# A change to a kernel

A Trainium2 kernel in raw Bass. Each change is traced through the code before it is run; then its result is given, and at the end why.

## The inputs

The reference program's inputs, by name, type and shape:

~~~text
L0_attn_x: float32 [2, 1024, 128]
L0_attn_Wq: float32 [128, 128]
L0_attn_Wk: float32 [128, 128]
L0_attn_Wv: float32 [128, 128]
L0_attn_Wo: float32 [128, 128]
L0_attn_Wd: float32 [1, 128]
L0_attn_bd: float32 [1]
L0_attn_out_scale: float32 [1]
L0_ffn_routers: float32 [4, 128, 16]
L0_ffn_W1: float32 [16, 128, 512]
L0_ffn_W2: float32 [16, 512, 128]
L1_attn_W_ctrl: float32 [128, 864]
L1_attn_b_ctrl: float32 [864]
L1_attn_W_block: float32 [64, 2, 2]
L1_attn_qconv_w: float32 [128, 4]
L1_attn_kconv_w: float32 [128, 4]
L1_attn_vconv_w: float32 [128, 4]
L1_attn_rms_m_w: float32 [8]
L1_attn_rms_v_w: float32 [128]
L1_attn_W_out: float32 [256, 128]
L1_attn_b_out: float32 [128]
L1_ffn_router_w: float32 [8, 128]
L1_ffn_router_b: float32 [8]
L1_ffn_expert_w: float32 [8, 128, 128]
L1_ffn_expert_b: float32 [8, 128]
~~~

## The kernel

This version passes the check below. Parts that the changes do not touch are left out, as marked.

~~~python
import math
import concourse.bass as bass
from concourse import mybir
from contextlib import ExitStack
F32 = mybir.dt.float32
BF16 = mybir.dt.bfloat16
I32 = mybir.dt.int32
ALU = mybir.AluOpType
ACT = mybir.ActivationFunctionType
AX_X = mybir.AxisListType.X
def build(nc, ins, out):
    x_in = ins["L0_attn_x"]
    B, S, D = x_in.shape
    P = 128
    N = B * S
    NT = N // P
# ... lines 17 to 23 left out
    G = 4
    NG = NT // G
# ... lines 26 to 30 left out
    E1 = ins["L1_ffn_expert_w"].shape[0]
    HD = ins["L1_attn_rms_m_w"].shape[0]
    H = D // HD
    K = ins["L1_attn_qconv_w"].shape[1]
    NCTRL = ins["L1_attn_W_ctrl"].shape[1]
    sizes = [D, D // 2, D, D, D, D, H, H, D]
    OFF = [sum(sizes[:n]) for n in range(len(sizes) + 1)]
    HS = 2
    HP = H // HS
    DP = D // HS
    CH = P // HS
    C = N // CH
    NC = S // C
    CB = 512 // C
    SB = 512 // DP
    XN = 2 * HD * HP * HD
    QR = 4
    JP = P // DP
# ... lines 49 to 54 stand in the diff
    VP = VC // 2
    ORDER = (0, 2, 1, 3)
    LAG = 3
    VQ = VP // 2
    VFINAL = 2
    VADD = VFINAL + 2 * (3 + B) + 1
# ... lines 61 to 65 left out
    HALVES_AT = {4: (0, 1), 6: (2, 3), 7: (4, 5), 8: (6, 7), 15: (14, 15), 20: (20, 21),
                 **{t: (t - 1,) for t in range(9, 15)}, **{t: (t,) for t in range(16, 20)}, **{t: (t + 1,) for t in range(21, C - 1)}}
# ... lines 68 to 72 left out
    VSTEPS = C - 12
    VPER = 3
    U_EV = 5 * NG + 3 * 2
    V_EV = U_EV + NG
    C_EV = V_EV + 2 * 2
    assert B * NC * HS == P and B * (D // 2) == P and OFF[-1] == NCTRL
# ... lines 79 to 82 left out
    with ExitStack() as ctx:
# ... lines 84 to 87 left out
        PS = ctx.enter_context(nc.psum_tensor("PS", [P, 8, 512], F32))
        W1s = sb("W1s", [P, E * FF])
        W2s = sb("W2s", [P, E * FC * D])
        xres = sb("xres", [P, NT, D])
        xrow = sb("xrow", [P, NT, XW])
        xcur = xrow[:, :, 0:D]
        xT = sb("xT", [P, N])
# ... lines 95 to 108 left out
        after = sb("after", [P, P])
# ... lines 110 to 148 left out
        wc = sb("wc", [P, NCTRL])
        ew_raw = sb("ew_raw", [P, E1, D])
        ewT = sb("ewT", [P, E1 * D])
        ebias = ew_raw[:, 0:G, :]
        rw1 = sb("rw1", [P, E1])
        rb1 = sb("rb1", [P, E1])
# ... lines 155 to 160 left out
        ogbias = sb("ogbias", [P, D])
# ... lines 162 to 165 left out
        wmrow16 = sb("wmrow16", [1, HS, HD, HP])
# ... lines 167 to 178 left out
        ones_row = sb("ones_row", [1, P])
        abraw = sb("abraw", [P, C, 2 * HP])
        ab = sb("ab", [P, C, 2 * HP])
        nstd = wraw[:, :, :].rearrange("p n d -> p (n d)").rearrange("p (n m) -> p n m", n=2)
        pred = ex[:, :, :].rearrange("p t e -> p (t e)")[:, 0:2 * HD * HP].rearrange("p (c h) -> p c h", h=HP)
# ... lines 184 to 192 left out
        lg1 = tcmpbuf[:, :].rearrange("p (n t e) -> p n t e", n=4, e=E1)
        sel = selbuf[:, :].rearrange("p (t e) -> p t e", t=NT)
        rev1 = rev[:, E - E1:E]
# ... lines 196 to 206 left out
        Mt = mpl.rearrange("p r i (t c) -> p r i t c", t=VL)
        Zt = zneg.rearrange("p r (t c) -> p r t c", t=VL)
        Kc = qT[:, :].rearrange("p (t h i) -> p t h i", t=C, h=HP)
        Qc = kT[:, :].rearrange("p (t h i) -> p t h i", t=C, h=HP)
        Vc = vtok[:, :, :].rearrange("p t d -> p (t d)").rearrange("p (t h i) -> p t h i", t=C, h=HP)
# ... lines 212 to 218 stand in the diff
        qeffT = u[4].rearrange("p (t c) -> p t c", t=C)
        olocT = swt[:, :, :].rearrange("p b (t c) -> p (b t) c", c=CH)
        PT = qT[:, 0:HD * CH].rearrange("p (i c) -> p i c", i=HD)
        QT = qT[:, HD * CH:2 * HD * CH].rearrange("p (j c) -> p j c", j=HD)
        QT0 = u[2][:, 0:HD * CH].rearrange("p (q m c) -> p q m c", q=HS, c=CH)
        Sall = kT[:, 0:HD * CH].rearrange("p (c j) -> p c j", j=HD)
        BD = u[3][:, U // 2:U // 2 + 2 * B * CG * DP].rearrange("p (n b c m) -> p n b c m", n=2, b=B, c=CG)
        BDS = u[3][:, 0:SR * B * CS * DP].rearrange("p (n b c m) -> p n b c m", n=SR, b=B, c=CS)
        gate = u[5].rearrange("p (t d) -> p t d", d=D)
# ... lines 228 to 231 left out
        scaled = u[6].rearrange("p (n e o) -> p n e o", n=2, e=E1)
# ... lines 233 to 238 left out
        selT = abraw[:, :, :].rearrange("p t h -> p (t h)")
        def part_rows(q):
            return slice(q * DP, (q + 1) * DP)
# ... lines 242 to 250 left out
        dve_seq = sem("dve_seq")
# ... lines 252 to 300 left out
        pa_ev = sem("pa_ev")
        pd_mm = sem("pd_mm")
        pd_ev = sem("pd_ev")
# ... lines 304 to 320 left out
        selT_ev = sem("selT_ev")
        x_new = sem("x_new")
# ... lines 323 to 325 left out
        rT_ev = sem("rT_ev")
        trans_mm = sem("trans_mm")
        trans_ev = sem("trans_ev")
        qt0_ready = sem("qt0_ready")
# ... lines 330 to 339 left out
        ysum_ev = sem("ysum_ev")
# ... lines 341 to 366 left out
        LD_L1 = 16 * (4 + 2 * 3 + 6 * B + HS * HD + 2 * HS + 3)
# ... lines 368 to 379 left out
        def _(sp):
            for g in range(NG):
                sp.dma_start(xres[:, g * G:(g + 1) * G, :], x_tiles[:, g * G:(g + 1) * G, :]).then_inc(ld_x[g], 16)
# ... lines 383 to 449 left out
            for t in range(G):
                sp.dma_start(ebias[32 * t:32 * t + E1, t, :], ins["L1_ffn_expert_b"][:, :]).then_inc(ld_ebias, 16)
            out_tiles = out.rearrange("b (t p) d -> p (b t) d", p=P)
            for n, g in enumerate(ORDER):
                sp.wait_ge(x3_ready, n + 1)
                sp.dma_start(out_tiles[:, g * G:(g + 1) * G, :], xres[:, g * G:(g + 1) * G, :]).then_inc(st_out, 16)
            sp.wait_ge(st_out, 16 * NG)
        @block.gpsimd
        def _(pool):
            seq = [0]
            def step(ins_):
                seq[0] += 1
                ins_.then_inc(pool_seq, 1)
                pool.wait_ge(pool_seq, seq[0])
# ... lines 464 to 512 left out
            pool.memset(ones_row[:, :], 1.0).then_inc(consts1, 1)
# ... lines 514 to 582 left out
            for n in range(4):
# ... lines 584 to 590 left out
                pool.wait_ge(pa_ev, U_EV)
                step(pool.tensor_tensor(mpl[:, r, i, :], mpl[:, r, i, :], (u0p, u1p)[r], ALU.mult))
            pool.wait_ge(pa_ev, C_EV)
            pool.wait_ge(unit_ready, 2)
            for t in range(C):
                pool.wait_ge(x_new, 2 * (t + 1))
# ... lines 597 to 622 left out
            pool.wait_ge(r_ready, C)
# ... lines 624 to 627 left out
            def result_base(n):
                tt = slice(ORDER[n] * G, (ORDER[n] + 1) * G)
                pool.wait_ge(vp_ev, n + 1)
                pool.wait_ge(ysum_ev, NG)
# ... lines 632 to 634 left out
                pool.tensor_tensor(xres[:, tt, :], xres[:, tt, :], vproj[:, tt, :], ALU.add).then_inc(xg_ready, 1)
# ... lines 636 to 648 left out
        def _(dve):
            seq = [0]
            def step(ins_):
                seq[0] += 1
                ins_.then_inc(dve_seq, 1)
                dve.wait_ge(dve_seq, seq[0])
            def mark(ins_):
                seq[0] += 1
                ins_.then_inc(dve_seq, 1)
                return seq[0]
            def norm_mean(n, g):
# ... lines 660 to 668 left out
                dve.tensor_tensor(xcur[:, tt, :], xres[:, tt, :], stat[:, 0, tt].unsqueeze(2).to_broadcast([P, G, D]),
                                  ALU.subtract).then_inc(centred, 1)
# ... lines 671 to 694 left out
            def route(l):
                ne = E + 1 if l == 0 else E
                for g in range(NG):
# ... lines 698 to 703 left out
                    dve.tensor_tensor(sh[:, tt, :], lg[:, :, 0:E], mx[:, tt].unsqueeze(2).to_broadcast([P, G, E]),
                                      ALU.subtract).then_inc(shifted, 1)
# ... lines 706 to 717 left out
                dve.wait_ge(dve_seq, rounded)
                count = mark(dve.tensor_scalar(ecnt[:, 0, :], ecnt[:, 0, :], ROUND * P, 1.0 / P, ALU.subtract, ALU.mult))
                dve.wait_ge(dve_seq, summed)
                mark(dve.reciprocal(xrow[:, :, D + 1], esum[:, :]))
                dve.wait_ge(dve_seq, count)
                step(dve.tensor_tensor_scan(ecnt[:, 1, :], one_e[:, :], ecnt[:, 0, :], 0.0, ALU.mult, ALU.add))
                step(dve.tensor_tensor(ecnt[:, 2, :], ecnt[:, 1, :], ecnt[:, 0, :], ALU.subtract))
                step(dve.scalar_tensor_tensor(out=rt[:, :, :],
                                              in0=ecnt[:, 2, :].unsqueeze(1).to_broadcast([P, NT, E]), scalar=float(P),
# ... lines 727 to 729 left out
                with nc.allow_low_precision(reason="whole numbers, one of them not zero"):
                    dve.tensor_reduce(pos[:, :], rt[:, :, :], AX_X, ALU.add).then_inc(pos_ready, 1)
                step(dve.tensor_tensor(tcmp[:, :, :], ecnt[:, 1, :].unsqueeze(1).to_broadcast([P, NS, E]),
                                       tix[:, :].unsqueeze(2).to_broadcast([P, NS, E]), ALU.is_le))
                step(dve.tensor_reduce(texp[:, 0, :], tcmp[:, :, :], AX_X, ALU.add))
                dve.tensor_scalar(tile_w[:, :], texp[:, 0, :], float(E - 1), float(FF), ALU.min, ALU.mult).then_inc(te_ready, 1)
                dve.wait_ge(te_ready, l + 1)
            def attention(b):
                for j in reversed(range(TB)):
# ... lines 739 to 745 left out
                    bank = 2 * (n % 2)
                    for h in range(0, w, 512):
                        e = min(w, h + 512)
                        o = dve.scalar_tensor_tensor(out=swt[:, n % 2, h:e], in0=PS[:, bank + h // 512, 0:e - h],
# ... lines 750 to 755 left out
                for g in range(TB // G):
                    dve.wait_ge(proj_mm, b * (TB // G) + g + 1)
                    tt = slice(b * TB + g * G, b * TB + (g + 1) * G)
                    dve.scalar_tensor_tensor(out=xres[:, tt, :], in0=PS[:, 6 + g, :].rearrange("p (t d) -> p t d", t=G),
                                             scalar=oscale[:, 0:1], in1=xres[:, tt, :],
                                             op0=ALU.mult, op1=ALU.add).then_inc(attn_added, 1)
            def prepare():
                dve.wait_ge(ld_l1, LD_L1)
                dve.wait_ge(consts1, 1)
                for n in range(2):
                    dve.wait_ge(pd_mm, n + 1)
                    dve.tensor_copy(ewT[:, n * 512:(n + 1) * 512], PS[:, 6 + n, :]).then_inc(pd_ev, 1)
                for q in range(HS):
                    dve.tensor_copy(wmrow16[:, q, :, :], wmrow[:, :].unsqueeze(2).to_broadcast([1, HD, HP])).then_inc(diag_ready, 1)
                step(dve.tensor_scalar(nwblk[:, :], wblk[:, :], -1.0, None, ALU.mult))
                dve.tensor_scalar(wo_v[:, :], wo_v[:, :], wvcol[:, 0:1], None, ALU.mult).then_inc(diag_ready, 1)
                dve.wait_ge(pd_mm, 3)
                dve.tensor_copy(wmcol[:, :], PS[:, 6, 0:1]).then_inc(pd_ev, 1)
                dve.wait_ge(pd_ev, 3)
                dve.wait_ge(diag_ready, HS + 1)
# ... lines 776 to 797 left out
            for l in range(L):
# ... lines 799 to 807 left out
                elif l == B + 1:
# ... lines 809 to 821 left out
            job = [3]
            def bank():
                dve.wait_ge(pd_mm, job[0] + 1)
                job[0] += 1
                return PS[:, 6 + (job[0] - 1) % 2, :]
            def conv(n):
                o = post[n].rearrange("p (b t) -> p b t", b=B)
                if n:
                    dve.wait_ge(tap_ready, n)
                    parts = [slice(0, B)]
                else:
                    dve.wait_ge(pads, 1)
                    parts = [slice(b, b + 1) for b in range(B)]
                for b in parts:
                    if n == 0:
                        dve.wait_ge(pa_ev, NG // B * b.stop)
# ... lines 838 to 847 left out
            def unit(n, dst):
# ... lines 849 to 851 left out
                dve.tensor_tensor(v, v, nstd[:, n, :].unsqueeze(2).to_broadcast([P, C * HP, HD]), ALU.mult).then_inc(unit_ready, 1)
                dve.wait_ge(unit_ready, n + 1)
            conv(0)
            dve.wait_ge(pa_ev, 2 * NG + 2)
            step(dve.tensor_scalar(kp, angp, 1.0 / TWO_PI, ROUND, ALU.mult, ALU.add))
            step(dve.tensor_scalar(kp, kp, ROUND, None, ALU.subtract))
# ... lines 858 to 861 left out
            dve.tensor_tensor(abraw[:, :, :], bank().rearrange("p (t h) -> p t h", t=C),
                              abbias[:, :].unsqueeze(1).to_broadcast([P, C, 2 * HP]), ALU.add).then_inc(pd_ev, 1)
            dve.wait_ge(pd_ev, job[0])
# ... lines 865 to 869 left out
                step(dve.tensor_scalar(cos_part[n], cosp, w if r else a, None, ALU.mult))
                dve.scalar_tensor_tensor(out=mpl[:, r, i, :], in0=sinp, scalar=a if r else nwblk[:, 2 * i + 1:2 * i + 2],
                                         in1=cos_part[n], op0=ALU.mult, op1=ALU.add).then_inc(prod_ready, 1)
            unit(0, Kc)
            unit(1, Qc)
# ... lines 875 to 890 stand in the diff
                dve.wait_ge(sh1, 1)
            def choose2():
                step(dve.scalar_tensor_tensor(out=lg1[:, 3, :, :], in0=lg1[:, 1, :, :], scalar=0.0,
                                              in1=rev1.unsqueeze(1).to_broadcast([P, NT, E1]),
                                              op0=ALU.is_ge, op1=ALU.mult))
                step(dve.tensor_reduce(first[:, :], lg1[:, 3, :, :], AX_X, ALU.max))
                step(dve.tensor_tensor(lg1[:, 0, :, :], lg1[:, 3, :, :], first[:, :].unsqueeze(2).to_broadcast([P, NT, E1]),
                                       ALU.is_equal))
                dve.wait_ge(ex1, 1)
                step(dve.tensor_reduce(esum[:, :], lg1[:, 2, :, :], AX_X, ALU.add))
                step(dve.reciprocal(wprob[:, :], esum[:, :]))
                dve.tensor_tensor(sel[:, :, 0:E1], lg1[:, 0, :, :], wprob[:, :].unsqueeze(2).to_broadcast([P, NT, E1]),
# ... lines 903 to 931 stand in the diff
                    choose2()
                elif t in SUM_AT:
                    expert_sum(SUM_AT.index(t))
                dve.wait_ge(dve_seq, outer_t)
# ... lines 936 to 951 stand in the diff
                    dve.wait_ge(vec_done, 1)
                t4 = sinp.rearrange("p (t c) -> p t c", t=VL)
                if n in (0, 2):
                    i = n // 2
                    step(dve.tensor_tensor(t4, Mt[:, r, i, :, :], y0[:, i, :].unsqueeze(1).to_broadcast([P, VL, VC]), ALU.mult))
                elif n == 1:
                    step(dve.tensor_tensor(Zt[:, r, :, :], Zt[:, r, :, :], t4, ALU.add))
                else:
                    b = n - 3
                    rows = slice(b * P // B, (b + 1) * P // B)
                    dve.tensor_tensor(vT[r * P // 2:(r + 1) * P // 2, b, :].rearrange("p (c t) -> p t c", t=VL),
                                      Zt[rows, r, :, :], t4[rows, :, :], ALU.add).then_inc(v_ready, 1)
                    if b == B - 1:
# ... lines 965 to 971 stand in the diff
                                  PT[:, :, b * NC:b * NC + CG].rearrange("p i c -> p c i").unsqueeze(3).to_broadcast([P, CG, HD, HP]),
                                  headin[:, :].unsqueeze(1).unsqueeze(1).to_broadcast([P, CG, HD, HP]),
                                  ALU.mult).then_inc(bd_first, 1)
            dve.wait_ge(trans_ev, 5)
            dve.wait_ge(s0_ready, 1)
            for b in range(B):
                dve.tensor_copy(Sall[:, b * NC + 1, :], QT[:, :, b * NC]).then_inc(s_ready[b], 1)
            def reads(n):
                half = ORDER[n]
                dve.wait_ge(corr_mm, B * (NC // 2 if half % 2 == 0 else NC))
                src = PS[:, half, :].rearrange("p (c t) -> p c t", t=C)
                cc = slice(half * (CH // NG), (half + 1) * (CH // NG))
                dve.tensor_tensor(oT[:, half * 512:(half + 1) * 512].rearrange("p (c t) -> p c t", t=C), src,
# ... lines 985 to 990 left out
            def normed(n):
# ... lines 992 to 994 left out
                cols = slice(half * 512, (half + 1) * 512)
                dve.scalar_tensor_tensor(out=mT[:, cols], in0=oT[:, cols], scalar=wmcol[:, 0:1], in1=PS[:, half, :],
                                         op0=ALU.mult, op1=ALU.mult).then_inc(m_ready, 1)
            def result(n):
                half = ORDER[n]
                tt = slice(half * G, (half + 1) * G)
                dve.wait_ge(out_mm, n + 1)
                dve.wait_ge(xg_ready, n + 1)
                step(dve.tensor_tensor(xcur[:, tt, :], PS[:, half, :].rearrange("p (t d) -> p t d", t=G), gate[:, tt, :], ALU.mult))
                dve.tensor_tensor(xres[:, tt, :], xres[:, tt, :], xcur[:, tt, :], ALU.add).then_inc(x3_ready, 1)
            for c in range(1, NC - 1):
# ... lines 1006 to 1011 left out
                elif VFINAL <= c < VADD - 1:
                    vec_final(c - VFINAL)
                elif c == VADD:
                    dve.wait_ge(vsq_ready, 2 * B)
                    dve.tensor_tensor(vsq[:, 0, :], vsq[:, 0, :], vsq[:, 1, :], ALU.add).then_inc(vadd_ready, 1)
                elif c == VINV:
                    dve.wait_ge(vstd_ready, 1)
                    dve.reciprocal(vinv[:, :], mx[:, :]).then_inc(vinv_ready, 1)
                for n in range(2):
                    if c == READS_AT + n:
                        reads(n)
                    elif c == LEN_AT + n:
                        lengths(n)
                    elif c == TURN_AT + n:
# ... lines 1026 to 1028 left out
            for b in range(B):
                dve.wait_ge(s_ready[b], NC - 1)
                c0 = b * NC + g * CS
                dve.tensor_tensor(BDS[:, g % SR, b, :, :].rearrange("p c (j h) -> p (c j) h", h=HP),
                                  Sall[:, c0:c0 + CS, :].rearrange("p c j -> p (c j)").unsqueeze(2).to_broadcast([P, CS * HD, HP]),
                                  headin[:, :].unsqueeze(1).to_broadcast([P, CS * HD, HP]),
# ... lines 1035 to 1046 left out
        def _(act):
            def norm_squares(n, g):
                act.wait_ge(centred, n * NG + g + 1)
                act.activation(xT[:, g * 512:(g + 1) * 512].rearrange("p (t d) -> p t d", t=G),
                               xcur[:, g * G:(g + 1) * G, :], ACT.Square).then_inc(squared, 1)
            def norm_roots(n, g):
                tt = slice(g * G, (g + 1) * G)
                act.wait_ge(ln_var, n * NG + g + 1)
                act.activation(stat[:, 2, tt], stat[:, 1, tt], ACT.Sqrt).then_inc(ln_std, 1)
            def tokens_T(l, g):
                act.wait_ge(xt_tr, l * NG + g + 1)
                act.activation(xT[:, g * 512:(g + 1) * 512], PS[:, g % 2, :], ACT.Copy).then_inc(xt_ready, 1)
# ... lines 1059 to 1063 left out
            def qkv():
                for n in range(3 * NG):
                    act.wait_ge(qkv_mm, n + 1)
                    bank = PS[:, 5 + n % 3, :]
# ... lines 1068 to 1072 left out
                    act.activation(dst, bank, ACT.Copy).then_inc(qkv_ready, 1)
            def attention(b):
# ... lines 1075 to 1082 left out
                for h in range(S // 512):
                    if b:
                        act.wait_ge(proj_mm, b * (TB // G))
                    act.activation(retT[:, h * 512:(h + 1) * 512], PS[:, 4 + h, :], ACT.Copy).then_inc(ret_ev, 1)
            def tile_act(l, i, c):
# ... lines 1088 to 1094 left out
                if c >= 2:
# ... lines 1096 to 1100 left out
                    act.activation(yring[:, r, :], PS[:, 4 + c % 2, 0:D], ACT.Copy,
# ... lines 1102 to 1123 left out
            job = [0]
            def bank():
                act.wait_ge(pa_mm, job[0] + 1)
                job[0] += 1
                return PS[:, 2 + (job[0] - 1) % 4, :]
            def plane(n, dst, func):
                by_chunk = dst.rearrange("p (t c) -> p c t", t=VL)
                for h in range(S // 512):
                    act.activation(by_chunk[:, h * 512 // VL:(h + 1) * 512 // VL, :], bank().rearrange("p (c t) -> p c t", t=VL),
                                   func, bias=pbias[:, n:n + 1]).then_inc(pa_ev, 1)
            def ctrl(n, g):
                b, a = g // (S // 512), K - 1 + g % (S // 512) * 512
                act.activation(pre[:, n, b, a:a + 512], bank(), ACT.Identity, bias=cbias[:, n:n + 1]).then_inc(pa_ev, 1)
            def first_tap(n):
                act.wait_ge(pads, 1)
                act.activation(post[n].rearrange("p (b t) -> p b t", b=B), pre[:, n, :, 0:S], ACT.Copy,
# ... lines 1140 to 1143 left out
            def chunked(n, dst):
                for g in range(NG):
                    o = bank()
                    act.activation(squares_of[n][:, g * 512:(g + 1) * 512], o, ACT.Square).then_inc(sq_ready, 1)
                    act.activation(dst[:, g * SB:(g + 1) * SB, :, :].rearrange("p t h i -> p (t h i)"), o, ACT.Copy).then_inc(pa_ev, 1)
# ... lines 1149 to 1162 left out
            for n in range(1, 3):
# ... lines 1164 to 1167 left out
                act.wait_ge(pa_ev, job[0])
# ... lines 1169 to 1173 left out
            chunked(0, Kc)
# ... lines 1175 to 1179 left out
            act.wait_ge(pd_ev, 4)
# ... lines 1181 to 1183 left out
            for g in range(NG):
                act.activation(Vc[:, g * SB:(g + 1) * SB, :, :].rearrange("p t h i -> p (t h i)"), bank(), ACT.Copy).then_inc(pa_ev, 1)
            def decayed(t):
                for h in range(HP):
                    o = act.activation(aX[:, :, h, :], X[t % 2][:, :, h, :],
                                       ACT.Copy, scale=ab[:, t, h:h + 1])
# ... lines 1190 to 1192 left out
            decayed(0)
            plane(2, zneg[:, 0, :], ACT.Silu)
            plane(3, zneg[:, 1, :], ACT.Silu)
            def reads_evac(g):
                if g == 0:
# ... lines 1198 to 1204 stand in the diff
                o.then_inc(rT_ev, 1)
            def expert_scale(n):
                t = n // 2
                if t >= 2:
                    act.wait_ge(ysum_mm, t - 1)
                act.wait_ge(y1_mm, t + 1)
                act.wait_ge(sel_ready, 1)
                for e in range(n % 2 * (E1 // 2), (n % 2 + 1) * (E1 // 2)):
                    o = act.activation(scaled[:, t % 2, e, :], PS[:, 4 + e // 4, e % 4 * D:(e % 4 + 1) * D], ACT.Copy,
                                       scale=sel[:, t, e:e + 1])
                if n % 2:
                    o.then_inc(y1_ev, 1)
            for t in range(C):
                if t:
                    act.wait_ge(x_new, 2 * t)
                    decayed(t)
                if t % G == 2 and t > G:
                    reads_evac(t // G - 1)
# ... lines 1223 to 1229 stand in the diff
                    act.activation(lg1[:, 2, :, :], lg1[:, 1, :, :], ACT.Exp).then_inc(ex1, 1)
                for n in HALVES_AT.get(t, ()):
# ... lines 1232 to 1241 stand in the diff
            act.activation(QT.rearrange("p (m j) c -> p j m c", j=JP), PS[:, 0, :].rearrange("p (j m c) -> p j m c", j=JP, c=CH),
                           ACT.Copy).then_inc(trans_ev, 1)
            act.wait_ge(trans_ev, 5)
            PTb = PT.rearrange("p i (b c) -> p b c i", b=B)
            def vec_proj(half):
# ... lines 1247 to 1249 left out
                for t in range(g * G, (g + 1) * G):
                    o = act.activation(vproj[:, t, :], PS[:, 6 + half % 2, t % G * D:(t % G + 1) * D],
                                       ACT.Copy, scale=vinv[:, t:t + 1])
# ... lines 1253 to 1263 left out
            def spread(n):
                half = ORDER[n]
                act.wait_ge(oinv_ready, n + 1)
                act.activation(oinvx[:, half * 512:(half + 1) * 512].rearrange("p (n j h) -> p n j h", j=HD, h=HP),
                               oinv[:, half * G * H:(half + 1) * G * H].rearrange("p (n h) -> p n h", h=HP)
                               .unsqueeze(2).to_broadcast([P, G * HS, HD, HP]), ACT.Copy).then_inc(oinvx_ready, 1)
            def blocks(g):
# ... lines 1271 to 1273 left out
                for h in range(HP):
                    o = act.activation(BD[:, g % 2, :, :, h::HP], PTb[:, :, g * CG:(g + 1) * CG, :],
                                       ACT.Copy, scale=headin[:, h:h + 1])
# ... lines 1277 to 1283 left out
            reads_evac(C // G - 1)
# ... lines 1285 to 1311 left out
        def _(pe):
# ... lines 1313 to 1322 left out
            def logits(l, g):
# ... lines 1324 to 1328 left out
                for n in range(G):
                    t = g * G + n
                    m = pe.matmul(PS[:, LOGIT_BANKS[g], n * ne:(n + 1) * ne], xT[:, t * P:(t + 1) * P], rhs, start=True, stop=True)
                m.then_inc(logits_mm, 1)
            def ranks(l, g):
# ... lines 1334 to 1337 left out
                for t in tiles:
                    if t < NT - 1:
                        later = PS[:, 3, (t + 1) * E:NT * E].rearrange("p (t e) -> p t e", e=E)
                        pe.matmul(later, ones_bf[:, :], hot[:, t:t + 1, :].to_broadcast([P, NT - 1 - t, E]),
# ... lines 1342 to 1346 left out
            def qkv():
                pe.wait_ge(w_ready, 1)
                for n in range(3 * NG):
                    if n >= 3:
                        pe.wait_ge(qkv_ready, n - 2)
                    bank = PS[:, 5 + n % 3, :]
                    g = n % NG
                    if n < 2 * NG:
                        m = pe.matmul(bank, wT[:, n // NG, :], xT[:, g * 512:(g + 1) * 512], start=True, stop=True)
                    else:
                        for t in range(G):
                            m = pe.matmul(bank[:, t * P:(t + 1) * P], xT[:, (g * G + t) * P:(g * G + t + 1) * P],
# ... lines 1359 to 1396 left out
            def prepare():
                pe.wait_ge(ld_l1, LD_L1)
                pe.wait_ge(pos_ready, B + 2)
                for n in range(2):
                    for e in range(4):
                        m = pe.transpose(PS[:, 6 + n, e * D:(e + 1) * D], ew_raw[:, n * 4 + e, :], ident[:, :])
                    m.then_inc(pd_mm, 1)
                pe.wait_ge(diag_ready, HS)
                pe.wait_ge(pd_ev, 1)
                pe.matmul(PS[:, 6, 0:1], wmrow16[0:1, :, :, :].rearrange("p q i h -> p (q i h)"), ident[0:1, 0:1],
                          start=True, stop=True).then_inc(pd_mm, 1)
                pe.wait_ge(pd_ev, 3)
# ... lines 1409 to 1433 left out
            for l in range(L):
# ... lines 1435 to 1451 left out
                elif l == B + 1:
# ... lines 1453 to 1460 left out
            pe.wait_ge(diag_ready, HS + 1)
            aj, dj = [0], [3]
            def abank():
                n = aj[0]
                aj[0] += 1
                if n >= 4:
                    pe.wait_ge(pa_ev, n - 3)
                return PS[:, 2 + n % 4, :]
            def dbank():
                n = dj[0]
                dj[0] += 1
                pe.wait_ge(pd_ev, n - 1)
                return PS[:, 6 + n % 2, :]
            def plane(first_col, stride):
                for h in range(S // 512):
                    o = abank()
                    for b in range(B):
                        m = pe.matmul(o[b * 64:(b + 1) * 64, :], wc[:, first_col:first_col + 63 * stride + 1:stride],
                                      xT[:, b * S + h * 512:b * S + (h + 1) * 512], start=True, stop=True)
                    m.then_inc(pa_mm, 1)
            def ctrl(part, g):
                pe.matmul(abank(), wc[:, OFF[part]:OFF[part + 1]], xT[:, g * 512:(g + 1) * 512],
                          start=True, stop=True).then_inc(pa_mm, 1)
            def by_step(v, t):
                return v.rearrange("p (c t) -> p t c", t=C)[:, t, :]
            def chunks(n):
                pe.wait_ge(post_ready, n + 1)
                for g in range(NG):
                    o = abank()
                    for t in range(SB):
                        v = by_step(post[n], g * SB + t)
                        pe.transpose(o[part_rows(0), t * DP:(t + 1) * DP], v[part_rows(0), :], ident[part_rows(0), part_rows(0)])
                        for q in range(1, HS):
                            m = pe.matmul(o[part_rows(q), t * DP:(t + 1) * DP], v[part_rows(q), :],
                                          ident[part_rows(q), part_rows(q)], start=True, stop=True)
# ... lines 1496 to 1502 left out
            for part in (3, 5):
                if part == 5:
                    plane(OFF[1], 1)
                for g in range(NG):
                    ctrl(part, g)
            o = dbank()
            w_ab = wc[:, OFF[6]:OFF[8]].rearrange("p (n q h) -> p q n h", n=2, q=HS)
            for t in range(C):
                for q in range(HS):
                    m = pe.matmul(o[part_rows(q), t * 2 * HP:(t + 1) * 2 * HP], by_step(xT[:, :], t), w_ab[:, q, :, :],
                                  start=True, stop=True)
            m.then_inc(pd_mm, 1)
            chunks(0)
            chunks(1)
            plane(OFF[0], 2)
            plane(OFF[0] + 1, 2)
# ... lines 1519 to 1525 stand in the diff
            pe.wait_ge(pa_ev, C_EV)
            def experts(t):
                if t:
                    pe.wait_ge(y1_ev, t)
                for n in range(E1 * D // 512):
                    m = pe.matmul(PS[:, 4 + n, :], xT[:, t * P:(t + 1) * P], ewT[:, n * 512:(n + 1) * 512],
                                  start=True, stop=True)
                m.then_inc(y1_mm, 1)
            def expert_sum(t):
                pe.wait_ge(y1_ev, t + 1)
                g, n = t // G, t % G
# ... lines 1537 to 1562 stand in the diff
                for q in range(HS):
                    for j in range(JP):
                        cols = slice(j * 512 // JP, (j + 1) * 512 // JP)
                        o = pe.matmul(PS[part_rows(q), 0, cols], perm[:, j * DP:(j + 1) * DP],
                                      QT0[:, q, :, :].rearrange("p m c -> p (m c)"), start=True, stop=True)
# ... lines 1568 to 1578 stand in the diff
                    m.then_inc(rT_mm, 1)
            experts(0)
# ... lines 1581 to 1589 stand in the diff
                    if t:
# ... lines 1591 to 1599 stand in the diff
                    experts(EXPERTS_AT[t])
                if t in SUMS_AT:
                    expert_sum(SUMS_AT[t])
                if t:
                    reads(t - 1)
            transitions()
            def correct(b, c):
                g = c // CS
                if c == 0 and b == 0:
                    pe.wait_ge(rT_ev, C // G)
# ... lines 1610 to 1615 left out
                for q in range(HS):
                    m = pe.matmul(PS[part_rows(q), ch // CB, (ch % CB) * C:(ch % CB + 1) * C], BDS[part_rows(q), g % SR, b, c % CS, :],
                                  qeffT[part_rows(q), :, ch], start=True, stop=True)
                m.then_inc(corr_mm, 1)
            def vec_squares(tiles):
                pe.wait_ge(vadd_ready, 1)
                pe.wait_ge(ysum_ev, NG)
# ... lines 1623 to 1660 left out
            reads(C - 1, range(0, HD // 2))
            pe.wait_ge(trans_ev, 5)
            for c in range(1, NC - 1):
                if c == 1:
                    pe.wait_ge(bd_first, B)
                elif c % CG == 0:
                    pe.wait_ge(bd_ready, c // CG)
                for b in range(B):
                    pe.wait_ge(s_ready[b], c)
                    for q in range(HS):
                        m = pe.matmul(PS[part_rows(q), 4 + b, 0:HD], BD[part_rows(q), (c // CG) % 2, b, c % CG, :],
                                      Sall[part_rows(q), b * NC + c, :], start=True, stop=True)
# ... lines 1673 to 1675 left out
                if c == 1:
                    reads(C - 1, range(HD // 2, HD))
# ... lines 1678 to 1682 left out
                for n in range(2):
                    if c == READS_AT + 1 + n:
                        mean_squares(n)
                    elif c == TURN_AT - 1 + n:
# ... lines 1687 to 1723 left out
~~~

## The check

Each version is built for the chip and then run in the instruction-level simulator with its race detector on. The run must end, and the outputs must be finite and agree with the reference within bounds. A version can fail by a data race, a semaphore race, a deadlock, NaN or inf, wrong values, a read of memory that it has not written, or a refusal by the build. The simulator fills memory that was never written with NaN and refuses most reads of bytes that still belong to an earlier tile.

## Change 1, to the kernel above

~~~diff
--- before.py
+++ after.py
@@ -49,6 +49,8 @@
     CG = 4
     LOGIT_BANKS = (2, 5, 6, 7)
     CS, SR = 2, 4
+    KB = 4
+    READ_BANKS = 2
     NCS = NC // CS
     VL = 16
     VC = S // VL
@@ -212,7 +214,10 @@
         bKc = wdec[:, :, :].rearrange("p b (t h i) -> p (b t) h i", h=HP, i=HD)
         xcur_f = xrow[:, :, :].rearrange("p t d -> p (t d)")[:, 0:XN]
         X = [v.rearrange("p (c h i) -> p c h i", h=HP, i=HD) for v in (xcur_f, u[0][:, 0:XN])]
-        tmp = u[1][:, 0:XN].rearrange("p (c h i) -> p c h i", h=HP, i=HD)
+        prodT = u[1][:, 0:XN // 2].rearrange("p (c h i) -> p c h i", h=HP, i=HD)
+        prodR = u[0][:, XN:XN + HD * HP * (HD + 1)].rearrange("p (c h i) -> p c h i", h=HP, i=HD + 1)
+        outer = [PS[:, 2 + n, :].rearrange("p (c h i) -> p c h i", h=HP, i=HD) for n in range(2)]
+        keys = PS[:, 7, :].rearrange("p (n t h i) -> p n t h i", n=2, t=KB, h=HP)
         aX = u[2][:, 0:XN].rearrange("p (c h i) -> p c h i", h=HP, i=HD)
         qX = [v.rearrange("p (c h i) -> p c h i", h=HP, i=HD)
               for v in (u[3][:, 0:XN], u[3][:, XN:2 * XN], u[1][:, XN:2 * XN], u[2][:, XN:2 * XN])]
@@ -875,16 +880,17 @@
             dve.wait_ge(xstate0, 1)
             dve.wait_ge(bk_ready, 1)
             dve.wait_ge(pa_ev, V_EV)
-            SUM_AT = [(C // NT * G) * (g + 1) + 4 for g in range(NG - 1)]
+            SUM_AT = [10, 17, 24]
             def expert_sum(g):
                 tt = slice(g * G, (g + 1) * G)
                 dve.wait_ge(ysum_mm, (g + 1) * G)
-                dve.tensor_tensor(xres[:, tt, :], xres[:, tt, :], PS[:, 6 + g % 2, :].rearrange("p (t d) -> p t d", t=G),
+                dve.tensor_tensor(xres[:, tt, :], xres[:, tt, :], PS[:, 6, :].rearrange("p (t d) -> p t d", t=G),
                                   ALU.add).then_inc(ysum_ev, 1)
             def route2():
-                dve.tensor_tensor(lg1[:, 0, :, :], bank()[:, 0:NT * E1].rearrange("p (t e) -> p t e", t=NT),
+                dve.wait_ge(pd_mm, 5)
+                dve.tensor_tensor(lg1[:, 0, :, :], PS[:, 1, 0:NT * E1].rearrange("p (t e) -> p t e", t=NT),
                               rb1[:, :].unsqueeze(1).to_broadcast([P, NT, E1]), ALU.add).then_inc(pd_ev, 1)
-                dve.wait_ge(pd_ev, job[0])
+                dve.wait_ge(pd_ev, 5)
                 step(dve.tensor_reduce(mx[:, :], lg1[:, 0, :, :], AX_X, ALU.max))
                 dve.tensor_tensor(lg1[:, 1, :, :], lg1[:, 0, :, :], mx[:, :].unsqueeze(2).to_broadcast([P, NT, E1]),
                                   ALU.subtract).then_inc(sh1, 1)
@@ -903,29 +909,38 @@
                                   ALU.mult).then_inc(sel_ready, 1)
                 dve.wait_ge(sel_ready, 1)
             T_, R_ = slice(0, HD), slice(HD, 2 * HD)
+            def next_keys(t):
+                tt = slice(t, t + KB)
+                dve.tensor_copy(keys[:, 0, :, :, :], Kc[:, tt, :, :]).then_inc(dve_seq, 1)
+                dve.tensor_copy(keys[:, 1, :, :, :], bKc[:, tt, :, :]).then_inc(dve_seq, 1)
+                seq[0] += 2
+                return seq[0]
+            dve.wait_ge(pa_ev, C_EV)
+            loaded = next_keys(0)
             for t in range(C):
                 x, xn = X[t % 2], X[(t + 1) % 2]
-                v = Vc[:, t, :, :].rearrange("p h j -> p j h")
-                key = Kc[:, t, :, :].unsqueeze(1).to_broadcast([P, HD, HP, HD])
-                bkey = bKc[:, t, :, :].unsqueeze(1).to_broadcast([P, HD, HP, HD])
+                key = keys[:, 0, t % KB, :, :].unsqueeze(1).to_broadcast([P, HD, HP, HD])
+                bkey = keys[:, 1, t % KB, :, :].unsqueeze(1).to_broadcast([P, HD, HP, HD])
                 if t == 0:
                     pred_t = mark(dve.tensor_copy(pred[:, T_, :], Kc[:, 0, :, :].rearrange("p h i -> p i h")))
-                    pred_r = mark(dve.tensor_scalar(pred[:, R_, :], v, -1.0, None, ALU.mult))
+                    sum_r = mark(dve.tensor_scalar(pred[:, R_, :], Vc[:, 0, :, :].rearrange("p h j -> p j h"), -1.0, None, ALU.mult))
+                    dve.wait_ge(dve_seq, loaded)
                     dve.wait_ge(dve_seq, pred_t)
-                    outer_t = mark(dve.tensor_tensor(tmp[:, T_, :, :], pred[:, T_, :].unsqueeze(3).to_broadcast([P, HD, HP, HD]),
+                    outer_t = mark(dve.tensor_tensor(outer[0], pred[:, T_, :].unsqueeze(3).to_broadcast([P, HD, HP, HD]),
                                                      bkey, ALU.mult))
                 else:
                     dve.wait_ge(x_new, 2 * t)
-                    prod_r = mark(dve.tensor_tensor(tmp[:, R_, :, :], x[:, R_, :, :], key, ALU.mult))
+                    prod_r = mark(dve.tensor_tensor(prodR[:, :, :, 0:HD], x[:, R_, :, :], key, ALU.mult))
                     dve.wait_ge(dve_seq, prod_t)
-                    pred_t = mark(dve.tensor_reduce(pred[:, T_, :], tmp[:, T_, :, :], AX_X, ALU.add))
+                    pred_t = mark(dve.tensor_reduce(pred[:, T_, :], prodT, AX_X, ALU.add))
                     dve.wait_ge(dve_seq, prod_r)
-                    sum_r = mark(dve.tensor_reduce(pred[:, R_, :], tmp[:, R_, :, :], AX_X, ALU.add))
+                    sum_r = mark(dve.tensor_reduce(pred[:, R_, :], prodR, AX_X, ALU.add))
                     dve.wait_ge(dve_seq, pred_t)
-                    outer_t = mark(dve.tensor_tensor(tmp[:, T_, :, :], pred[:, T_, :].unsqueeze(3).to_broadcast([P, HD, HP, HD]),
+                    outer_t = mark(dve.tensor_tensor(outer[0], pred[:, T_, :].unsqueeze(3).to_broadcast([P, HD, HP, HD]),
                                                      bkey, ALU.mult))
-                    dve.wait_ge(dve_seq, sum_r)
-                    pred_r = mark(dve.tensor_tensor(pred[:, R_, :], pred[:, R_, :], v, ALU.subtract))
+                dve.wait_ge(dve_seq, sum_r)
+                outer_r = mark(dve.tensor_tensor(outer[1], pred[:, R_, :].unsqueeze(3).to_broadcast([P, HD, HP, HD]),
+                                                 bkey, ALU.mult))
                 if t == ROUTE_AT:
                     route2()
                 elif t == ROUTE_AT + 2:
@@ -936,16 +951,18 @@
                 dve.wait_ge(ax_ready, t + 1)
                 if t >= 2:
                     dve.wait_ge(r_ready, t - 1)
-                dve.tensor_tensor(xn[:, T_, :, :], aX[:, T_, :, :], tmp[:, T_, :, :], ALU.subtract).then_inc(x_new, 1)
-                dve.wait_ge(dve_seq, pred_r)
-                outer_r = mark(dve.tensor_tensor(tmp[:, R_, :, :], pred[:, R_, :].unsqueeze(3).to_broadcast([P, HD, HP, HD]),
-                                                 bkey, ALU.mult))
+                dve.tensor_tensor(xn[:, T_, :, :], aX[:, T_, :, :], outer[0], ALU.subtract).then_inc(x_new, 1)
                 if t < C - 1:
+                    mark(dve.tensor_scalar(prodR[:, :, :, HD], Vc[:, t + 1, :, :].rearrange("p h j -> p j h"), -1.0, None, ALU.mult))
+                    if (t + 1) % KB == 0:
+                        dve.wait_ge(dve_seq, outer_r)
+                        loaded = next_keys(t + 1)
+                        dve.wait_ge(dve_seq, loaded)
                     dve.wait_ge(x_new, 2 * t + 1)
-                    prod_t = mark(dve.tensor_tensor(tmp[:, T_, :, :], xn[:, T_, :, :],
-                                                    Kc[:, t + 1, :, :].unsqueeze(1).to_broadcast([P, HD, HP, HD]), ALU.mult))
+                    prod_t = mark(dve.tensor_tensor(prodT, xn[:, T_, :, :],
+                                                    keys[:, 0, (t + 1) % KB, :, :].unsqueeze(1).to_broadcast([P, HD, HP, HD]), ALU.mult))
                 dve.wait_ge(dve_seq, outer_r)
-                dve.tensor_tensor(xn[:, R_, :, :], aX[:, R_, :, :], tmp[:, R_, :, :], ALU.subtract).then_inc(x_new, 1)
+                dve.tensor_tensor(xn[:, R_, :, :], aX[:, R_, :, :], outer[1], ALU.subtract).then_inc(x_new, 1)
             def vec_final(n):
                 r, n = n // (3 + B), n % (3 + B)
                 if r == 0 and n == 0:
@@ -965,7 +982,7 @@
                         dve.wait_ge(v_ready, B * (r + 1))
             dve.wait_ge(trans_mm, 1)
             dve.tensor_copy(QT0.rearrange("p q m c -> p m q c"),
-                            PS[:, 6, :].rearrange("p (m q c) -> p m q c", q=HS, c=CH)).then_inc(qt0_ready, 1)
+                            PS[:, 7, :].rearrange("p (m q c) -> p m q c", q=HS, c=CH)).then_inc(qt0_ready, 1)
             dve.wait_ge(trans_ev, 4)
             for b in range(B):
                 dve.tensor_tensor(BD[:, 0, b, :, :].rearrange("p c (i h) -> p c i h", h=HP),
@@ -1198,7 +1215,7 @@
                     act.wait_ge(planes_ready, 1)
                 act.wait_ge(rT_mm, G * (g + 1))
                 tt = slice(g * G, (g + 1) * G)
-                bank = PS[:, g % 4, :].rearrange("p (t q c) -> p q t c", t=G, q=HS)
+                bank = PS[:, g % READ_BANKS, :].rearrange("p (t q c) -> p q t c", t=G, q=HS)
                 for n, dst in enumerate((qeffT, olocT)):
                     for q in range(HS):
                         o = act.activation(dst[part_rows(q), tt, :], bank[part_rows(n), q, :, :], ACT.Copy)
@@ -1223,7 +1240,7 @@
                 if 2 <= t < 2 + NG:
                     g = t - 2
                     act.wait_ge(gate_mm, g + 1)
-                    act.activation(gate[:, g * G:(g + 1) * G, :].rearrange("p t d -> p (t d)"), PS[:, 7, :],
+                    act.activation(gate[:, g * G:(g + 1) * G, :].rearrange("p t d -> p (t d)"), PS[:, 6, :],
                                    ACT.Sigmoid).then_inc(gate_ev, 1)
                 if t == ROUTE_AT + 1:
                     act.wait_ge(sh1, 1)
@@ -1232,10 +1249,10 @@
                     expert_scale(n)
                 if t == SELT_AT:
                     act.wait_ge(selT_mm, 1)
-                    act.activation(selT, PS[:, 6, :], ACT.Copy).then_inc(selT_ev, 1)
+                    act.activation(selT, PS[:, 1, :], ACT.Copy).then_inc(selT_ev, 1)
             for n in range(2):
                 act.wait_ge(trans_mm, 2 + n)
-                bank = PS[:, 1 + n, :].rearrange("p (i q c) -> p q i c", q=HS, c=CH)
+                bank = PS[:, 2 + n, :].rearrange("p (i q c) -> p q i c", q=HS, c=CH)
                 for q in range(HS):
                     act.activation(PT[part_rows(q), 4 * n:4 * n + 4, :], bank[part_rows(0), q, :, :], ACT.Copy).then_inc(trans_ev, 1)
             act.wait_ge(trans_mm, 4)
@@ -1519,7 +1536,7 @@
             chunks(2)
             plane(OFF[2], 2)
             plane(OFF[2] + 1, 2)
-            o = dbank()
+            o = PS[:, 1, :]
             for t in range(NT):
                 m = pe.matmul(o[:, t * E1:(t + 1) * E1], xT[:, t * P:(t + 1) * P], rw1[:, :], start=True, stop=True)
             m.then_inc(pd_mm, 1)
@@ -1537,26 +1554,24 @@
                 if t == 0:
                     pe.wait_ge(selT_ev, 1)
                     pe.wait_ge(ld_ebias, 16 * G)
-                if n == 0 and g >= 2:
-                    pe.wait_ge(ysum_ev, g - 1)
-                if n == 0 and g == 1:
                     pe.wait_ge(gate_ev, NG)
-                o = PS[:, 6 + g % 2, n * D:(n + 1) * D]
+                if n == 0 and g:
+                    pe.wait_ge(ysum_ev, g)
+                o = PS[:, 6, n * D:(n + 1) * D]
                 for e in range(E1):
                     pe.matmul(o, ident[:, :], scaled[:, t % 2, e, :], start=(e == 0), stop=False)
                 pe.matmul(o, selT[:, g * P:(g + 1) * P], ebias[:, n, :], start=False, stop=True).then_inc(ysum_mm, 1)
             def transitions():
                 pe.wait_ge(x_new, 2 * C)
                 x = X[C % 2]
-                pe.wait_ge(ysum_ev, NG - 1)
                 for m in range(HD // JP):
-                    o = pe.transpose(PS[:, 6, m * P:(m + 1) * P],
+                    o = pe.transpose(PS[:, 7, m * P:(m + 1) * P],
                                      x[:, HD + m * JP:HD + (m + 1) * JP, :, :].rearrange("p j h i -> p (j h i)"), ident[:, :])
                 o.then_inc(trans_mm, 1)
                 pe.wait_ge(rT_ev, C // G - 1)
                 for n in range(2):
                     for i in range(4):
-                        o = pe.transpose(PS[part_rows(0), 1 + n, i * P:(i + 1) * P],
+                        o = pe.transpose(PS[part_rows(0), 2 + n, i * P:(i + 1) * P],
                                          x.rearrange("p c h i -> p (c h) i")[:, 0:DP, n * 4 + i], ident[:, :])
                     o.then_inc(trans_mm, 1)
                 pe.wait_ge(qt0_ready, 1)
@@ -1568,11 +1583,13 @@
                 o.then_inc(trans_mm, 1)
             def reads(t, part=range(HD)):
                 g = t // G
-                if t % G == 0 and g >= 4:
-                    pe.wait_ge(rT_ev, g - 3)
+                if t % G == 0 and g >= READ_BANKS:
+                    pe.wait_ge(rT_ev, g - READ_BANKS + 1)
+                elif t % G == 0 and g == 1:
+                    pe.wait_ge(selT_ev, 1)
                 pe.wait_ge(r_ready, t + 1)
                 for i in part:
-                    m = pe.matmul(PS[:, g % 4, (t % G) * P:(t % G + 1) * P],
+                    m = pe.matmul(PS[:, g % READ_BANKS, (t % G) * P:(t % G + 1) * P],
                                   qX[t % QR].rearrange("p c h i -> p (c h) i")[:, :, i], ident[:, :],
                                   start=(i == 0), stop=(i == HD - 1))
                 if part.stop == HD:
@@ -1581,9 +1598,9 @@
             for t in range(C):
                 if t == SELT_AT - 1:
                     pe.wait_ge(sel_ready, 1)
-                    pe.wait_ge(pd_ev, dj[0])
+                    pe.wait_ge(pd_ev, 5)
                     for g in range(NG):
-                        m = pe.transpose(PS[:, 6, g * P:(g + 1) * P], sel[:, g * G:(g + 1) * G, :].rearrange("p t e -> p (t e)"),
+                        m = pe.transpose(PS[:, 1, g * P:(g + 1) * P], sel[:, g * G:(g + 1) * G, :].rearrange("p t e -> p (t e)"),
                                          ident[:, :])
                     m.then_inc(selT_mm, 1)
                 if t < NG:
@@ -1591,9 +1608,9 @@
                         pe.wait_ge(gate_ev, t)
                     for n in range(G):
                         tt = t * G + n
-                        pe.matmul(PS[:, 7, n * D:(n + 1) * D], xT[:, tt * P:(tt + 1) * P], wc[:, OFF[8]:OFF[9]],
+                        pe.matmul(PS[:, 6, n * D:(n + 1) * D], xT[:, tt * P:(tt + 1) * P], wc[:, OFF[8]:OFF[9]],
                                   start=True, stop=False)
-                        m = pe.matmul(PS[:, 7, n * D:(n + 1) * D], ones_row[0:1, :], ogbias[0:1, :],
+                        m = pe.matmul(PS[:, 6, n * D:(n + 1) * D], ones_row[0:1, :], ogbias[0:1, :],
                                       start=False, stop=True)
                     m.then_inc(gate_mm, 1)
                 if t in EXPERTS_AT:
~~~

### Trace

1. Hunks in order.
 - Constants: `KB = 4` and `READ_BANKS = 2` are new.
 - Views: `tmp` goes. `prodT` is u[1][0:XN//2], `prodR` is u[0] from XN with rows of HD+1, `outer` is PSUM banks 2 and 3, `keys` is bank 7.
 - DVE: `SUM_AT` becomes 10, 17, 24. `expert_sum` reads bank 6. `route2` reads bank 1 with literal counts 5.
 - DVE loop: `next_keys`, both outer products into PSUM, -V as a ninth column of `prodR`.
 - DVE after the loop: QT0 comes from bank 7.
 - ACT: read evacuation from g%2, gate from 6, selT from 1, PT from 2+n.
 - PE: route matmul, selT and reads touch banks 0 and 1; gate and sums bank 6; transitions banks 7, 2, 3. The waits on `gate_ev`, `ysum_ev`, `selT_ev` move.

2. Sizes. `PT` fills 4 entries per bank over two banks, so HD = 8; DP = 64 gives HP = 8 and XN = 1024. `VADD`, `ORDER` and the four groups fit NT = 16, N = 2048, CH = 64, C = 32. `outer[n]` is 8·8·8 = 512 fp32, one bank. `keys` is 2·4·8·8 = 512, one bank. `prodR` is 8·8·9 = 576, columns 1024 to 1599; `qX` slices u[1] to 2·XN, so u rows have at least 2048. In bounds.

3. Operand legality. `outer_t` takes `pred` (SBUF) and `bkey` (PSUM); the state update takes `aX` (SBUF) and `outer` (PSUM); `prod_r` and `prod_t` take X (SBUF) and a key (PSUM). The Trainium skill's PSUM page allows VectorE one PSUM tensor input and 4-byte writes; each instruction has one, and the views of PS are F32. `prodR[:, :, :, 0:HD]` has c and h steps 72 and 9, which merge; with the broadcast key there are at most three free dims, as many as the BD product already has. Legal.

4. Do banks 2, 3 and 7 still belong to someone at the first write? ACT evacuates 2 to 5 up to C_EV. DVE has `dve.wait_ge(pa_ev, C_EV)` before `next_keys(0)`. Does that wait close a cycle? ACT reaches C_EV after `decayed(0)` and planes 2 and 3, PE before its own C_EV wait; the printed part needs only earlier DVE work. Bank 7 last held the a/b logits (job 3), read by DVE, with `dve.wait_ge(pd_ev, job[0])`. Closed.

5. Route in bank 1. PE adds no wait: `o = PS[:, 1, :]`. The earlier reader of bank 1 is `tokens_T`, which writes xT. The ctrl matmuls read all of xT before this point, so the evacuation must have been waited on; that wait is in lines left out. Counts: prepare gives pd_mm 3, a/b 4, route 5; pd_ev is 3, 4, then 5 from `route2`. The literals agree. selT overwrites bank 1 after `pe.wait_ge(pd_ev, 5)`.

6. First trip of the loop. t=0: pred_t = K, sum_r = -V, waits on `loaded`, pred_t, sum_r; both outers. T update waits outer_t and ax_ready 1. The ninth column then gets -V of step 1. x_new 1, `prod_t`, wait outer_r, R update, x_new 2. t=1: wait x_new 2, `prod_r` fills columns 0 to 7, the reduce over nine gives the sum minus V. Every byte of the reduce is written: columns 0..7 by `prod_r`, column 8 one trip earlier, with a smaller dve_seq count than `prod_r`. The same value as the removed subtract.

7. Middle trip t=3: (t+1)%4 = 0. `dve.wait_ge(dve_seq, outer_r)` covers prod_r, outer_t and outer_r of t=3, the last readers of the old keys; `next_keys(4)` copies 4..7 and is waited on before `prod_t`. Last reload: t=27 loads 28..31. t=31 has no reload. WAR on `outer[0]`: x_new 2t waited at the next trip. WAR on column 8: written after sum_r, which precedes outer_r's issue by a wait. WAR on `prodT`: pred_t waited first. All closed.

8. Reads in two banks. Group g≥2 waits `rT_ev` g-1: reads(8) at PE trip 9 needs evac(0), at ACT trip 6; reads(12) at trip 13 needs evac(1), at ACT trip 10. Always earlier. Group 1 waits `selT_ev` at PE trip 5. Could PE stop there ahead of the selT transposes? SELT_AT is left out. But ACT at trip 7 runs expert_scale(4), waiting `ysum_mm` 1, and expert_sum(0) waits `selT_ev`; the passing order therefore needs SELT_AT ≤ 6, so the transposes come at PE trip ≤ 5, ahead of reads(4). While PE waits there, Pool can run as far as its QR ring of 4 allows, and DVE trip 5 needs only r_ready 4. With SELT_AT = 6, ACT first needs experts(1); that tile's PE trip is left out, and an experts call at trip 5 still stands before reads(4).

9. Bank 6 shared by gate and sums. expert_sum(0) waits `gate_ev` NG, reached at ACT trip 5, which needs x_new 10 (DVE t=4) and gate_mm 4 (PE trip 3). No loop. Group g waits `ysum_ev` g, so DVE has read the previous group. Sum waits move earlier: DVE t=10 needs ysum_mm 4. ACT finishes tile 3 at trip 8, tile 7 at 15, tile 11 at 22, two trips before 10, 17, 24. PE can reach trip 11 while DVE stands in t=10, since reads(9) at trip 10 is satisfied; so expert_sum(3) must sit at trip 11 or before. SUMS_AT is left out; `HALVES_AT` ends each group two trips ahead, which fits. Scale waits: tile 6 at trip 13 needs ysum_mm 5, which needs ysum_ev 1 from t=10. Fine.

10. Transitions. `pe.wait_ge(x_new, 2 * C)` covers the last readers of keys and outers, since the last R update waits outer_r. Bank 7 is then free, and `ysum_ev` is no longer needed there. Banks 2 and 3 likewise. The perm matmuls write bank 0, last held by reads group 6; `rT_ev` 7 means evac(6) is done. Group 7 lives in bank 1, untouched by transitions, including the split reads(C-1). `correct` waits rT_ev 8 before banks 0 to 3. DVE's QT0 read of bank 7 is guarded by `qt0_ready` before PE goes on. Consumers name 7 and 2+n too.

11. Who else uses u[0] above XN? The printed views give u[0] only to X[1] (below XN). Full-width earlier users would also collide with X[1], whose first write comes just before the first `prodR` write. Users of the upper half alone would be in lines left out; none is printed.

12. Weighing. No fault follows from the printed lines. The riskiest new access is the `keys` reload in bank 7 over live readers; `dve.wait_ge(dve_seq, outer_r)` closes it. The residual doubts are unseen schedule constants (SUMS_AT, EXPERTS_AT, deadlock) and unseen owners of u[0]'s upper half (race). The forecast is a pass.

Verdict before the run: it passes the check (chance of passing: 77 in 100).

### Result

The version passed the check. It also gave the right result on a Trainium2 chip.

## Why change 1 passed

A near version failed with a data race:

~~~text
PsumBankConflict: PSUM bank conflict (core 0): DVE WRITE(PS) and the earlier PE WRITE(PS) both use PSUM bank 2, partitions 0-31, and nothing orders them: the earlier instruction is PE instruction #1790 and engine DVE is only synchronized with PE instructions through #1785.
Prior Instruction I-9442 :  PE Matmult wait:S[pa_ev]>=29 out=[dt.float32@PS_set+1024:[[4096, 64], [1, 512]]] in=[dt.float32@xT_set:[[2048, 128], [1, 512]], dt.float32@wc_set+193:[[864, 128], [2, 64]]] start_tensor_calc=True stop_tensor_calc=True tile_size=(128, 64) tile_position=(0, 0) 
[cut]
~~~

From that version to this one:

~~~diff
--- before.py
+++ after.py
@@ -916,5 +916,5 @@
                 seq[0] += 2
                 return seq[0]
-            dve.wait_ge(pd_ev, 4)
+            dve.wait_ge(pa_ev, C_EV)
             loaded = next_keys(0)
             for t in range(C):
~~~

The weakest point is the first write into PSUM banks that the setup still uses. `outer` puts DVE's products in banks 2 and 3, which `abank()` hands out for planes. The constants give `U_EV` 26, `V_EV` 30 and `C_EV` 34. After `V_EV`, jobs 30 to 33 remain, in banks 4, 5, 2 and 3. ACT raises `pa_ev` to 34 only when it has read the last of them, so `dve.wait_ge(pa_ev, C_EV)` puts `outer_t` and `outer_r` behind both the PE writes and ACT's reads.

The near version had `dve.wait_ge(pd_ev, 4)`. That count is already met by the earlier `dve.wait_ge(pd_ev, job[0])`, so it adds nothing, and DVE was ordered only by `dve.wait_ge(pa_ev, V_EV)`. The message's PE matmul waits `S[pa_ev]>=29`, which is job 32, bank 2; its `wc_set+193` is `OFF[2] + 1` with OFF[2] = 192, so it is `plane(OFF[2] + 1, 2)`. The DVE write is likely `outer_t` at t = 0, which the message does not name.

The deciding rule is the message's, and the Trainium skill's PSUM page agrees: two engines on one bank and quadrant must be ordered. Before the change the products went to SBUF as `tmp`, so the wait was not needed. This version also ran right on a chip.

The trace in hindsight. Step 4 decided it: it asked whether banks 2, 3 and 7 still had an owner and closed with `dve.wait_ge(pa_ev, C_EV)`, the line the near version lacked. Step 12 ranked the `keys` reload as riskiest; the near run broke at the first use of bank 2 instead. Steps 5, 8, 9 and 11 rested partly on left-out lines: the wait before bank 1 is reused, `SELT_AT`, `EXPERTS_AT`, `SUMS_AT`, and owners of the upper half of u[0]. The pass settles these for this version: no deadlock from the schedule and no race reported on u[0] or bank 1.

To carry over. When a change moves an engine's temporaries from SBUF into PSUM banks that a setup phase rotates through, compute which jobs land in those banks and check that the first write is ordered after the evacuation of the last such job, not just after an earlier count or a semaphore that does not imply it.
